# A change to a kernel

A Trainium2 kernel in raw Bass. Each change is traced through the code before it is run; then its result is given, and at the end why.

## The inputs

The reference program's inputs, by name, type and shape:

~~~text
L0_attn_x: float32 [8, 512, 256]
L0_attn_ln_w: float32 [2, 256]
L0_attn_ln_b: float32 [2, 256]
L0_attn_in_proj_w: float32 [2, 1160, 256]
L0_attn_conv_w: float32 [2, 640, 4]
L0_attn_conv_b: float32 [2, 640]
L0_attn_dt_bias: float32 [2, 8]
L0_attn_A_log: float32 [2, 8]
L0_attn_D: float32 [2, 8]
L0_attn_rms_w: float32 [2, 512]
L0_attn_out_proj_w: float32 [2, 256, 512]
L0_ffn_gate_w: float32 [256, 8]
L0_ffn_gate_b: float32 [8]
L0_ffn_w1: float32 [8, 256, 2048]
L0_ffn_b1: float32 [8, 2048]
L0_ffn_w2: float32 [8, 1024, 256]
L0_ffn_b2: float32 [8, 256]
~~~

## The kernel

This version passes the check below. Parts that the changes do not touch are left out, as marked.

~~~python
from contextlib import ExitStack
# ... lines 2 to 7 stand in the diff
ACT = mybir.ActivationFunctionType
AX = mybir.AxisListType
P = 128
NB, T, D = 8, 512, 256
NK = T // P
KD = D // P
NH, HD, DS = 8, 64, 64
DI = NH * HD
NCT = DI // P
NC = NCT + 1
TAPS = 4
DPROJ = 2 * DI + 2 * DS + NH
OX, OBC, ODT = DI, 2 * DI, 2 * DI + 2 * DS
EPS = 1e-5
NE, FF = 8, 1024
# ... lines 23 to 29 stand in the diff
NJ = (2 * NTOK) // P + NE - 1
NJ += -NJ % WB
NJT = NJ + WB
LG = NK
PLAIN = ["dt", "c4", "c0", "c1", "c2", "c3", "z0", "z1", "z2", "ln0", "ln1", "z3"]
# ... lines 35 to 40 stand in the diff
NCOUNT_Z = 2 * (NK - 1)
def at_least(eng, sem, count):
    if isinstance(count, int) and count <= 0:
        return
    eng.wait_ge(sem, count)
class Chain:
    def __init__(self, eng, sem, per, unit):
        self.eng, self.sem, self.base, self.per, self.n = eng, sem, per * unit, per, 0
    def link(self, ins):
        self.n += 1
        ins.then_inc(self.sem, 1)
        self.eng.wait_ge(self.sem, self.base + self.n)
    def close(self):
        assert self.n == self.per, (self.n, self.per)
class Step:
    def __init__(self, u, half, layer, parity, fills, half_base, first=False, last=False, s3=False):
        self.u, self.h, self.layer, self.q = u, half, layer, parity
        self.fills, self.hb = fills, half_base
        self.first, self.last, self.s3 = first, last, s3
        self.epilogue = isinstance(u, int) and u >= MAMBA_UNITS
        self.next_layer = 1 if (layer == 1 or (isinstance(u, int) and u == NB - 1)) else 0
    def fill(self, name):
        p = self.fills.index(name)
        return p % 2, self.hb + p // 2
# ... lines 65 to 71 left out
        self.u6, self.st = (NCOUNT_Z * self.u), st
# ... lines 73 to 80 left out
def schedule(eng, body, prologue, epilogue):
    prologue(Step(-1, -1, 0, 1, FIRST, 0))
    body(Step(0, 0, 0, 0, PLAIN, 7, first=True))
    with eng.Fori(0, 3) as i:
        for r in range(2):
            body(Step(2 * i + (1 + r), i + r, 0, (1 + r) % 2, PLAIN, 6 * (2 * i) + (13 + 6 * r)))
    body(Step(7, 3, 0, 1, PLAIN, 49))
    body(Step(8, 4, 1, 0, PLAIN, 55))
# ... lines 89 to 98 stand in the diff
    queue = nc.dram_tensor("queue", [DUMMY + 4 * P, D], F32, kind="Internal").ap()
    answer = nc.dram_tensor("answer", [NJ * P, D], F32, kind="Internal").ap()
    ctx = ExitStack()
    with ctx:
        def sb(name, shape, dt=F32):
            return ctx.enter_context(nc.sbuf_tensor(name, shape, dt))
        def sem(name):
            return ctx.enter_context(nc.semaphore(name))
        ident = sb("ident", [P, P])
        tri_le = sb("tri_le", [P, P])
        tri_gt = sb("tri_gt", [P, P])
        tri_lt = sb("tri_lt", [P, P])
        ones = sb("ones", [P, P])
        zeros = sb("zeros", [P, D])
        half_neg = sb("half_neg", [P, NK])
        iota_e = sb("iota_e", [P, NE])
        qbase = sb("qbase", [P, NE])
        route = sb("route", [P, NTILE, 4])
        count = sb("count", [P, NE])
        jrow = sb("jrow", [P, NJT])
# ... lines 119 to 124 stand in the diff
            at = [0]
            def carve(*shape, dt=F32):
# ... lines 127 to 132 stand in the diff
                if dt is not F32:
                    ap = ap.bitcast(dt)
                if len(shape) == 2:
                    ap = ap.rearrange("p (a b) -> p a b", a=shape[0])
                elif len(shape) == 3:
                    ap = ap.rearrange("p (a b c) -> p a b c", a=shape[0], b=shape[1])
                elif len(shape) == 4:
                    ap = ap.rearrange("p (a b c d) -> p a b c d", a=shape[0], b=shape[1], c=shape[2])
                return ap
# ... lines 142 to 161 stand in the diff
        decay, mix = carve(2, NH, P), carve(2, NH, P)
        cbm = carve(2, P)
        bs = carve(2, DS)
# ... lines 165 to 168 left out
        gT = carve(2, NCT, P)
        junk = carve(DI)
        ob = carve(2, NK, D)
        x1T = carve(KD, T)
# ... lines 173 to 179 left out
        gap, p2 = carve(NK), carve(NK)
        oh1, oh2, oh = carve(NK, NE), carve(NK, NE), carve(NK, NE)
# ... lines 182 to 194 stand in the diff
        rows_u = carve(NTILE, 2)
        nt, end = carve(NE), carve(NE)
        tcmp = carve(NE, NTILE)
# ... lines 198 to 205 stand in the diff
        fsum, fin = carve(2, LG, D), carve(2, LG, D)
        fst, fmv = carve(2, LG, 6), carve(2, LG, 2)
        fve, fsd, frs = carve(2, LG), carve(2, LG), carve(2, LG)
        pa = [ctx.enter_context(nc.psum_tensor(f"pa{i}", [P, T], F32)) for i in range(2)]
        pe_ = [ctx.enter_context(nc.psum_tensor(f"pe{i}", [P, T], F32)) for i in range(2)]
        pt = ctx.enter_context(nc.psum_tensor("pt", [P, T], F32))
        pm = ctx.enter_context(nc.psum_tensor("pm", [P, T], F32))
        py = ctx.enter_context(nc.psum_tensor("py", [P, T], F32))
        pz = ctx.enter_context(nc.psum_tensor("pz", [P, T], F32))
# ... lines 215 to 225 left out
        a_free = [sem("a_free0"), sem("a_free1")]
# ... lines 227 to 252 left out
        stored = [sem("stored0"), sem("stored1")]
# ... lines 254 to 259 left out
        scattered = [sem("scattered0"), sem("scattered1")]
        c_dve1, c_dve2, c_dve3 = sem("c_dve1"), sem("c_dve2"), sem("c_dve3")
        c_act, c_prep, c_pool = sem("c_act"), sem("c_prep"), sem("c_pool")
# ... lines 263 to 269 stand in the diff
        silu_done = [sem("silu_done0"), sem("silu_done1")]
        act_done = sem("act_done")
        o_full, o_ready = sem("o_full"), sem("o_ready")
        ans_out = [sem(f"ans_out{i}") for i in range(WB)]
# ... lines 274 to 282 left out
        GATE, VALUE = [pe_[0], pe_[1]], [pa[0], pa[1]]
# ... lines 284 to 289 left out
        def _(sp):
# ... lines 291 to 294 left out
            def load_hln(w):
# ... lines 296 to 299 left out
                if w < NB:
                    sp.dma_start(hln[:, q], rows(x, w)).then_inc(hln_in[q], 16)
                else:
                    b = min(w - NB, NB - 1)
                    sp.wait_ge(stored[b % 2], 16 * (b // 2 + 1) + 16)
                    sp.dma_start(hln[:, q], rows(h1, b)).then_inc(hln_in[q], 16)
# ... lines 306 to 329 left out
            for s in range(2):
                row = DUMMY + (2 + s) * P
                sp.dma_start(queue[row:row + P, :], zeros[:, :]).then_inc(stored[s], 16)
            for u in range(MAMBA_UNITS + 1):
                q = u % 2
                if u < MAMBA_UNITS:
                    at_least(sp, h_ready, u - 1)
                    if u >= 2:
                        sp.wait_ge(hx_out[q], 16 * (min(u - 2, NB - 2 + q) // 2 + 1))
                    sp.dma_start(hres[:, q], rows(x, u) if u < NB else rows(hx, u - NB)).then_inc(hres_in[q], 16)
                if 1 <= u <= NB:
                    sp.wait_ge(h_ready, u)
                    sp.dma_start(rows(h1, u - 1), ob[:, 1 - q]).then_inc(stored[1 - q], 16)
                    sp.wait_ge(hx_ready, u)
                    sp.dma_start(rows(hx, u - 1), hres[:, 1 - q]).then_inc(hx_out[1 - q], 16)
                if u > NB:
                    b = u - 1 - NB
                    sp.wait_ge(x1_ready, b + 1)
                    sp.dma_start(x1_rows[b * T:(b + 1) * T, :].rearrange("(k p) d -> p k d", p=P),
                                 x1b[:, 1 - q]).then_inc(stored[1 - q], 16)
                if u + 3 <= MAMBA_UNITS:
                    load_hln(u + 3)
            sp.wait_ge(plan_done, 1)
            for e in range(NE):
                end_e = sp.value_load(plan_i[0:1, 3 * NJT + e:3 * NJT + e + 1], min_val=0, max_val=NTOK)
                sp.dma_start(queue[bass.ds(end_e + e * QROWS, P), :], zeros[:, :]).then_inc(padded, 16)
            sp.wait_ge(padded, 16 * NE)
            for s in range(2):
                sp.wait_ge(scattered[s], 16 * 2 * NK * (NB // 2) + 16)
                sp.wait_ge(stored[s], 16 * NB + 16)
# ... lines 360 to 383 stand in the diff
                sp.dma_start(back[:, q], x1_rows[bass.ds((2 * i + q) * T, T), :].rearrange(
                    "(k p) d -> p k d", p=P)).then_inc(x1_back[q], 16)
            def store_out(i, q):
                sp.wait_ge(f_out, 2 * i + (q + 1))
                sp.sem_inc(hop, 1)
                sp.dma_start(out[bass.ds((2 * i + q) * T, T), :].rearrange("(k p) d -> p k d", p=P),
# ... lines 390 to 392 left out
            with sp.Fori(1, NB // 2) as i:
                for q in range(2):
                    sp.wait_ge(f_sum, 2 * i + (q - 1))
                    sp.sem_inc(hop, 1)
# ... lines 397 to 400 left out
            for q in range(2):
                sp.wait_ge(out_done[q], 16 * (NB // 2))
        @block.tensor
        def _(pe):
# ... lines 405 to 408 left out
            def s1_fill(st, name):
# ... lines 410 to 420 left out
                elif name == "dt":
                    if isinstance(v, int) and v == 0:
                        pe.wait_ge(a_free[0], 1)
                        pe.wait_ge(a_free[1], 1)
                    else:
                        pe.wait_ge(a_free[0], st.hb)
                        pe.wait_ge(a_free[1], st.hb - 1)
# ... lines 428 to 450 left out
            def s3_fill(st, name):
                w_q = 1 - st.q
                if name in ("t0", "t1"):
                    d = int(name[1])
                    if d == 0:
                        pe.wait_ge(x1_ready, st.u - NB)
# ... lines 457 to 460 left out
                elif name == "lg":
                    for n in ("t0", "t1"):
                        bank, before = st.fill(n)
                        pe.wait_ge(a_free[bank], before + 1)
# ... lines 465 to 470 left out
                else:
                    pe.wait_ge(oh_ready, st.u - NB)
# ... lines 473 to 536 left out
            def body(st):
                s1, s3 = not st.last, st.s3
                c = [Chunk(st, k) for k in range(NK + 1)]
                do_fills(st, ["dt", "c4", "c0"] * s1)
                chunk_b(c[0])
                chunk_a(c[1])
                chunk_c(c[0])
                do_fills(st, ["c1"] * s1)
                chunk_d(c[0])
                do_fills(st, ["c2"] * s1)
                chunk_b(c[1])
                chunk_a(c[2])
                chunk_c(c[1])
                do_fills(st, ["c3"] * s1)
                chunk_d(c[1])
                do_fills(st, ["t0", "t1"] * s3 + ["z0"] * s1)
                chunk_b(c[2])
                chunk_a(c[3])
                chunk_c(c[2])
                do_fills(st, ["lg"] * s3 + ["z1"] * s1)
                chunk_d(c[2])
                do_fills(st, ["z2"] * s1 + ["rk"] * s3)
                chunk_b(c[3])
                if s1:
                    chunk_a(c[4])
                chunk_c(c[3])
                do_fills(st, ["ln0", "ln1"] * s1)
                chunk_d(c[3])
                do_fills(st, ["z3"] * s1)
            def prologue(st):
                do_fills(st, FIRST)
                chunk_a(Chunk(st, NK))
# ... lines 569 to 612 stand in the diff
            def wait_fill(st, name):
                bank, before = st.fill(name)
                e.wait_ge(a_full[bank], before + 1)
                return bank, before
            def ln_out(st, name):
# ... lines 618 to 620 left out
                e.sem_inc(hop, 1)
                e.activation(uT[:, wq, d, :], pa[bank][:, :], ACT.Identity,
                             scale=lnw[:, bass.ds(w, 1), d], bias=lnb[:, bass.ds(w, 1), d]).then_inc(a_free[bank], 1)
# ... lines 624 to 631 left out
            def conv_first(st, c):
# ... lines 633 to 637 left out
                e.activation(acc[:, mq], pa[bank][:, :], ACT.Identity, scale=cw[:, l, ct, TAPS - 1:TAPS],
                             bias=cb[:, l, ct:ct + 1]).then_inc(acc_init, 1)
            def conv_tanh(st, c):
# ... lines 641 to 643 left out
                e.wait_ge(a_free[bank], before + 1)
                e.activation(th[:, mq], acc[:, mq], ACT.Tanh).then_inc(tanh_ready, 1)
            def z_tanh(st, k):
                bank, _ = wait_fill(st, f"z{k}")
                if k >= 2:
                    b2_, before = st.fill(f"z{k - 2}")
                    e.wait_ge(a_free[b2_], before + 1)
                e.activation(zt[:, k % 2], pa[bank][:, :], ACT.Tanh, scale=0.5).then_inc(zt_ready, 1)
            def softplus(st):
# ... lines 653 to 656 left out
                e.activation(l1, e1, ACT.Ln, bias=1.0).then_inc(sp_ln, 1)
            def chunk_a(c):
# ... lines 659 to 661 left out
                e.activation(xs[:, kq].rearrange("p h d -> p (h d)"), pt[:, :], ACT.Copy).then_inc(pt_free, 1)
                e.wait_ge(pm_full, c.use("a") + 1)
                e.activation(ex[:, kq].rearrange("p s h -> p (s h)"), CS, ACT.Exp)
                e.activation(bs[:, kq], BTR, ACT.Copy).then_inc(pm_read, 1)
# ... lines 666 to 670 left out
            def chunk_c(c):
# ... lines 672 to 677 left out
                e.activation(gT[:, kq].rearrange("p c t -> p (c t)"), pt[:, :], ACT.Copy).then_inc(pt_free, 1)
            def chunk_d(c):
                if c.k == 0:
                    e.wait_ge(stored[c.q], 16 * c.st.h + 16)
                e.wait_ge(pm_full, c.use("o") + 1)
                e.activation(ob[:, c.q, c.k, :], OUT, ACT.Copy).then_inc(pm_free, 1)
            def x1_out(st, d):
                bank, _ = wait_fill(st, f"t{d}")
                e.activation(x1T[:, d, :], pa[bank][:, :], ACT.Copy).then_inc(a_free[bank], 1)
            def gap_exp(st):
                e.wait_ge(gap_ready, st.u - NB)
                e.activation(p2, gap, ACT.Exp).then_inc(p2_ready, 1)
            def body(st):
                s1, s3 = not st.last, st.s3
# ... lines 692 to 755 left out
            def epilogue(st):
                x1_out(st, 0)
                x1_out(st, 1)
                gap_exp(st)
            e.wait_ge(params, 16 * N_PARAMS)
            e.activation(aneg, aneg, ACT.Exp).then_inc(c_prep, 1)
# ... lines 762 to 781 stand in the diff
            with e.Fori(1, NJ // WB) as i:
                for r in range(WB):
                    tile(i, r)
            with e.Fori(0, NB // 2) as i:
# ... lines 786 to 789 left out
        def _(dve):
            def ln_stats(w, hw, wq):
# ... lines 792 to 796 left out
                dve.sem_inc(hop, 1)
# ... lines 798 to 801 left out
                dve.tensor_scalar(ve, mv[:, :, 1], EPS, None, ALU.add).then_inc(ln_var, 1)
# ... lines 803 to 812 left out
            def dt_first(st):
# ... lines 814 to 817 left out
                ins.then_inc(a_free[bank], 1)
                dve.wait_ge(a_free[bank], st.fill("dt")[1] + 1)
# ... lines 820 to 826 left out
            def taps(st, c, ch):
# ... lines 828 to 837 left out
                ins.then_inc(a_free[bank], 1)
# ... lines 839 to 848 left out
            def z_gate(st, k):
# ... lines 850 to 852 left out
                dve.scalar_tensor_tensor(zs[:, vq, k, :], zt[:, k % 2], 1.0, pa[bank][:, :], ALU.add,
                                         ALU.mult).then_inc(a_free[bank], 1)
            def end_a(st):
                dve.wait_ge(ss_ready, 4 * st.u)
                dve.tensor_scalar(sve, ss[:, 1 - st.q], 1.0 / (4 * DI), EPS, ALU.mult, ALU.add).then_inc(sve_ready, 1)
            def end_b(st):
                wq = 1 - st.q
                dve.wait_ge(srs_ready, st.u)
                dve.wait_ge(pm_free, 8 * st.u + (0 if st.epilogue else 1))
# ... lines 862 to 885 left out
            def chunk_b2(c):
# ... lines 887 to 895 left out
                dve.tensor_tensor(y2[:, kq], py.rearrange("p (h d) -> p h d", h=NH), other[:, kq],
                                  ALU.add).then_inc(y_free, 1)
                if k < NK - 1:
# ... lines 899 to 902 left out
                    else:
                        dve.wait_ge(sd_ready, 2 * c.u + k)
                        dve.tensor_tensor(state[0:DS, kq], new, state_d[0:DS], ALU.add).then_inc(z_free, 1)
            def s3_stats(st):
# ... lines 907 to 912 left out
                dve.sem_inc(hop, 1)
# ... lines 914 to 916 left out
                dve.tensor_scalar(rve, rmv[:, :, 1], EPS, None, ALU.add).then_inc(r_var, 1)
                return ch
            def s3_apply(st):
                wq = 1 - st.q
                dve.wait_ge(r_rs, st.u - NB)
                before = st.h - 1 if wq == 1 else st.h
                dve.wait_ge(stored[wq], 16 * before + 16)
                dve.wait_ge(scattered[wq], 128 * (before - 4) + 16)
# ... lines 925 to 928 left out
            def s3_top(st, ch):
                bank, before = wait_fill(st, "lg")
                src = pa[bank][:, 0:NK * NE].rearrange("p (k e) -> p k e", k=NK)
                dve.tensor_tensor(logit, src, gb.unsqueeze(1).to_broadcast([P, NK, NE]), ALU.add).then_inc(a_free[bank], 1)
                dve.wait_ge(a_free[bank], before + 1)
                dve.sem_inc(hop, 1)
# ... lines 935 to 937 left out
                dve.sem_inc(hop, 1)
# ... lines 939 to 941 left out
                dve.tensor_tensor(gap, top8[:, :, 1], top8[:, :, 0], ALU.subtract).then_inc(gap_ready, 1)
                ch.link(dve.tensor_copy(top_f, top_i))
                iota = iota_e[:, :].unsqueeze(1).to_broadcast([P, NK, NE])
                dve.tensor_tensor(oh1, iota, top_f[:, :, 0].unsqueeze(2).to_broadcast([P, NK, NE]), ALU.is_equal)
                ch.link(dve.tensor_tensor(oh2, iota, top_f[:, :, 1].unsqueeze(2).to_broadcast([P, NK, NE]), ALU.is_equal))
                dve.tensor_tensor(oh, oh1, oh2, ALU.add).then_inc(oh_ready, 1)
            def s3_place(st, ch):
# ... lines 949 to 952 left out
                dve.wait_ge(p2_ready, st.u - NB)
# ... lines 954 to 959 left out
                dve.tensor_tensor(pos[:, 1:NK, :], rank[:, 1:NK, :], base[:, 0:NK - 1, :], ALU.add).then_inc(a_free[bank], 1)
                dve.wait_ge(a_free[bank], before + 1)
# ... lines 962 to 973 left out
            def body(st):
                s1, s3 = not st.last, st.s3
# ... lines 976 to 1054 left out
            def epilogue(st):
                end_a(st)
                end_b(st)
                ch3 = s3_stats(st)
                s3_apply(st)
                s3_top(st, ch3)
                s3_place(st, ch3)
# ... lines 1062 to 1076 left out
            schedule(dve, body, prologue, epilogue)
            at = [0]
            def step(ins):
                at[0] += 1
                ins.then_inc(c_plan, 1)
                dve.wait_ge(c_plan, at[0])
            def cells(ap, n=NJT):
# ... lines 1084 to 1090 stand in the diff
            step(dve.tensor_tensor(tcmp, cnt.unsqueeze(2).to_broadcast([P, NE, NTILE]),
                                   j128.unsqueeze(1).to_broadcast([P, NE, NTILE]), ALU.is_gt))
            step(dve.tensor_reduce(nt, tcmp, AX.X, ALU.add))
            step(dve.tensor_copy(end[0:1, 0:1], nt[0:1, 0:1]))
# ... lines 1095 to 1113 stand in the diff
                step(dve.tensor_tensor(behind, route[:, :, 2 + s].unsqueeze(2).to_broadcast([P, NTILE, NE - 1]),
                                       qbase[:, 1:NE].unsqueeze(1).to_broadcast([P, NTILE, NE - 1]), ALU.is_ge))
# ... lines 1116 to 1141 stand in the diff
                                          rows_u[:, bass.ds(LG * (2 * i + q), LG), s])
                ins.then_inc(idx_ready, 1)
            def finish(i, q, ahead):
# ... lines 1145 to 1147 left out
                dve.sem_inc(hop, 1)
# ... lines 1149 to 1163 left out
                dve.sem_inc(hop, 1)
# ... lines 1165 to 1167 left out
                dve.tensor_scalar(fve[:, q], fmv[:, q, :, 1], EPS, None, ALU.add).then_inc(f_var, 1)
# ... lines 1169 to 1177 left out
                dve.sem_inc(f_out, 1)
# ... lines 1179 to 1188 left out
        def _(pool):
            own = [0]
            def next_(ins):
                own[0] += 1
                ins.then_inc(c_pool, 1)
                pool.wait_ge(c_pool, own[0])
            next_(pool.memset(zeros[:, :], 0.0))
            for s in range(2):
                row = DUMMY + s * P
# ... lines 1198 to 1205 stand in the diff
            pool.tensor_scalar(qbase[:, :], jrow[:, 0:NE], float(QROWS), 0.0, ALU.mult, ALU.add)
            pool.tensor_scalar(count[:, :], jrow[:, 0:NE], float(QROWS), 0.0, ALU.mult, ALU.add)
            pool.affine_select(out=tri_le[:, :], in_=ones[:, :], compare_op=ALU.is_ge, fill=0.0, base=0,
                               pattern=[[1, P]], channel_multiplier=-1)
            pool.affine_select(out=tri_lt[:, :], in_=ones[:, :], compare_op=ALU.is_gt, fill=0.0, base=0,
                               pattern=[[1, P]], channel_multiplier=-1)
            pool.affine_select(out=tri_gt[:, :], in_=ones[:, :], compare_op=ALU.is_gt, fill=0.0, base=0,
                               pattern=[[-1, P]], channel_multiplier=1)
            next_(pool.affine_select(out=ident[:, :], in_=ones[:, :], compare_op=ALU.is_equal, fill=0.0, base=0,
                                     pattern=[[-1, P]], channel_multiplier=1))
# ... lines 1216 to 1221 stand in the diff
            def end(st):
                pool.wait_ge(sve_ready, st.u)
                pool.tensor_tensor(srs, sve, half_neg[:, :], ALU.pow).then_inc(srs_ready, 1)
            def add_x(st):
                wq = 1 - st.q
                pool.wait_ge(h_ready, st.u)
                pool.tensor_tensor(hres[:, wq], ob[:, wq], hres[:, wq], ALU.add).then_inc(hx_ready, 1)
            def rsqrt_x1(st):
                pool.wait_ge(r_var, st.u - NB)
                pool.tensor_tensor(rrs, rve, half_neg[:, :], ALU.pow).then_inc(r_rs, 1)
            def scatter(st, first, end_):
                wq = 1 - st.q
                if first == 0:
                    pool.wait_ge(slot_ready, st.u - NB)
                    pool.sem_inc(hop, 1)
                for m in range(first, end_):
                    pool.indirect_dma_start(queue, bass.IndirectOffsetOnAxis(ap=slot[:, wq, m:m + 1], axis=0),
                                            x1b[:, wq, m % NK, :], None).then_inc(scattered[wq], 16)
# ... lines 1240 to 1254 left out
            def gated(c):
                n, k, kq = c.n, c.k, c.kq
                if k > 0:
                    pool.wait_ge(z_free, c.u6 + 2 * k)
                    pool.wait_ge(xd_ready, n + 1)
                    pool.tensor_tensor(y1[:, kq], y1[:, kq], xd[:, kq], ALU.add).then_inc(ysum_ready, 1)
                pool.wait_ge(y_free, n + 1)
                before = {0: -1, 1: 1, 2: 3, 3: 5}[k]
                if isinstance(c.u, int) and c.u == 0 and k < 2:
                    before = 0
                at_least(pool, pt_free, 8 * c.u + before if before or k >= 2 else 0)
                pool.tensor_tensor(g[:, kq], y2[:, kq], zs[:, c.q, k].rearrange("p (h d) -> p h d", h=NH),
                                   ALU.mult).then_inc(g_ready, 1)
            def body(st):
# ... lines 1269 to 1274 stand in the diff
                    rsqrt_x1(st)
                if not st.first and not st.s3:
# ... lines 1277 to 1282 stand in the diff
                operands(c[3])
                gated(c[3])
                if not st.last:
                    operands(c[4])
                if st.s3:
                    scatter(st, 0, 2 * NK)
# ... lines 1289 to 1291 left out
            def epilogue(st):
                end(st)
                rsqrt_x1(st)
# ... lines 1295 to 1307 stand in the diff
                pool.wait_ge(idx_ready, 2 * i + (q + 1))
                if not first:
                    pool.wait_ge(f_sum, 2 * i + (q - 1))
                pool.sem_inc(hop, 1)
                for s, dst in enumerate((got1, got2)):
                    for k in range(LG):
                        m = s * LG + k
                        pool.indirect_dma_start(dst[:, q, k, :], None, answer,
                                                bass.IndirectOffsetOnAxis(ap=slot_c[:, q, m:m + 1], axis=0)
# ... lines 1317 to 1322 left out
def kernel(**inputs):
# ... lines 1324 to 1327 left out
    def get(name):
        return _np.asarray(inputs["L0_" + name])
# ... lines 1330 to 1332 left out
    def by_partition(a, tiles):
        return a.reshape(NE, tiles, P, -1).transpose(0, 2, 1, 3).reshape(NE, P, -1)
    laid = {
        "x": get("attn_x"),
        "w_in": get("attn_in_proj_w").transpose(0, 2, 1),
        "conv_w": columns(get("attn_conv_w"), NC),
        "conv_b": columns(get("attn_conv_b"), NC),
        "ln_w": columns(get("attn_ln_w"), KD),
        "ln_b": columns(get("attn_ln_b"), KD),
        "dt_bias": get("attn_dt_bias"),
        "a_log": get("attn_A_log"),
        "d_skip": get("attn_D"),
        "rms_w": columns(get("attn_rms_w"), NCT),
# ... lines 1346 to 1353 stand in the diff
    arrays, args = {}, []
    for name, a in laid.items():
        a = _np.ascontiguousarray(a)
        arrays[f"in_{name}"] = a
        args.append(nc.dram_tensor(f"in_{name}", a.shape, _mybir.dt.from_np(a.dtype), kind="ExternalInput").ap())
    args.append(nc.dram_tensor("out_0", (NTOK, D), F32, kind="ExternalOutput").ap())
    build(nc, *args)
    r = _run(nc, [arrays], core_ids=[0])
    return r.results[0]["out_0"].reshape(NB, T, D)
~~~

## The check

Each version is built for the chip and then run in the instruction-level simulator with its race detector on. The run must end, and the outputs must be finite and agree with the reference within bounds. A version can fail by a data race, a semaphore race, a deadlock, NaN or inf, wrong values, a read of memory that it has not written, or a refusal by the build. The simulator fills memory that was never written with NaN and refuses most reads of bytes that still belong to an earlier tile. The race detector takes semaphore waits and drains, with what follows from them, as order. Queue order serves between TensorE's matmuls and transposes, except in the row-tile case below; on another engine it does not order a compute instruction's write after an earlier compute instruction's read, whatever the distance. It also counts as data races, when nothing orders them, two engines on one PSUM bank and 32-partition quadrant, reads included; two matmuls from different row tiles of one tiling mode into one bank and quadrant; and two Pool instructions in which different Q7 cores both read or both write the same 16 partitions, the cores being counted from each operand's start partition. A wait on an engine's compute instruction covers its earlier compute instructions. Most reads of SBUF or PSUM bytes last written under another tensor's name are refused, padding included.

## Change 1, to the kernel above

~~~diff
--- before.py
+++ after.py
@@ -2,6 +2,7 @@
 import concourse.bass as bass
 from concourse import mybir
 F32 = mybir.dt.float32
+F16 = mybir.dt.float16
 I32 = mybir.dt.int32
 U32 = mybir.dt.uint32
 ALU = mybir.AluOpType
@@ -23,7 +24,9 @@
 NF = FF // P
 NTOK = NB * T
 NTILE = NTOK // P
-WEX = KD * 2 * FF + NF * D + 2 * NF
+W1N, W2N = KD * 2 * FF, NF * D
+WEX = W1N + W2N
+S1, S2 = 16.0, 32.0
 QROWS = NTOK + P
 DUMMY = NE * QROWS
 WB = 3
@@ -35,6 +38,7 @@
 WITH3 = ["dt", "c4", "c0", "c1", "c2", "c3", "t0", "t1", "z0", "lg", "z1", "z2", "rk", "ln0", "ln1", "z3"]
 FIRST = ["ln0", "ln1"] + PLAIN[:-3] + ["ln0n", "ln1n", "z3"]
 ONLY3 = ["t0", "t1", "lg", "rk"]
+LAST_HB = 109
 USES = {"a0": -1, "a1": 1, "o0": 2, "a2": 3, "o1": 4, "a3": 5, "o2": 6, "o3": 8}
 CONV_ORDER = ["c4", "c0", "c1", "c2", "c3"]
 MAMBA_UNITS = 2 * NB
@@ -89,10 +93,10 @@
     with eng.Fori(0, 3) as i:
         for r in range(2):
             body(Step(2 * i + (9 + r), i + (4 + r), 1, (1 + r) % 2, WITH3, 16 * i + (61 + 8 * r), s3=True))
-    body(Step(15, 7, 1, 1, ONLY3, 109, last=True, s3=True))
-    epilogue(Step(16, 8, 1, 0, ONLY3, 111, s3=True))
+    body(Step(15, 7, 1, 1, ONLY3, LAST_HB, last=True, s3=True))
+    epilogue(Step(16, 8, 1, 0, ONLY3, LAST_HB + 2, s3=True))
 def build(nc, x, w_in, conv_w, conv_b, ln_w, ln_b, dt_bias, a_log, d_skip, rms_w, w_out,
-          gate_w, gate_b, w_exp, b2, out):
+          gate_w, gate_b, w_exp, b1, b2, out):
     h1 = nc.dram_tensor("h1", [NB, T, D], F32, kind="Internal").ap()
     hx = nc.dram_tensor("hx", [NB, T, D], F32, kind="Internal").ap()
     x1_rows = nc.dram_tensor("x1_rows", [NTOK, D], F32, kind="Internal").ap()
@@ -119,6 +123,8 @@
         jdum = sb("jdum", [P, NJT])
         jrow_i = sb("jrow_i", [P, NJT], I32)
         jdum_i = sb("jdum_i", [P, NJT], I32)
+        sign_i = sb("sign_i", [P, NE], I32)
+        sign = sb("sign", [P, NE])
         ARENA = 49600
         arena = sb("arena", [P, ARENA])
         def carver():
@@ -127,6 +133,8 @@
                 n = 1
                 for s in shape:
                     n *= s
+                if dt is F16:
+                    n //= 2
                 ap = arena[:, at[0]:at[0] + n]
                 at[0] += n
                 assert at[0] <= ARENA, at[0]
@@ -142,20 +150,19 @@
             return carve
         carve = carver()
         win = carve(2, KD, DPROJ)
+        hln = carve(2, NK, D)
+        uT = carve(2, KD, T)
+        acc, th = carve(2, T), carve(2, T)
+        zt = carve(2, DI)
+        xcT = carve(2, NCT, T)
         wout = carve(2, NCT, D)
         cw, cb = carve(2, NC, TAPS), carve(2, NC)
         lnw, lnb = carve(MAMBA_UNITS + 1, KD), carve(MAMBA_UNITS + 1, KD)
         rmsw = carve(2, NCT)
         dtb, aneg, dsk = carve(2, NH), carve(2, NH), carve(2, NH)
         gw, gb = carve(KD, NE), carve(NE)
-        hln = carve(2, NK, D)
         hres = carve(2, NK, D)
-        x1b = carve(2, NK, D)
-        uT = carve(2, KD, T)
-        acc, th = carve(2, T), carve(2, T)
-        xcT = carve(2, NCT, T)
         bT, cT = carve(2, T), carve(2, T)
-        zt = carve(2, DI)
         zs = carve(2, NK, DI)
         tri_a = carve(2, NH, P)
         xs, dtx, xw, xd = carve(2, NH, HD), carve(2, NH, HD), carve(2, NH, HD), carve(2, NH, HD)
@@ -182,13 +189,17 @@
         pos, pick, base = carve(NK, NE), carve(2, NK, NE), carve(NK, NE)
         pw = carve(NK, 4)
         slot = carve(2, 2 * NK, dt=U32)
+        x1b = carve(2, NK, D)
         carve = carver()
-        wex = carve(WB, WEX)
-        b2b = carve(WB, D)
+        w_raw = carve(WEX)
+        w_split = carve(2, 2, WEX, dt=F16)
+        b1a, b1v = carve(NE, 2 * NF), carve(NE, NF)
+        b2a = carve(NE, D)
         xq = carve(WB, D)
-        xqT = carve(WB, KD, P)
+        xh, xl = carve(WB, KD, P, dt=F16), carve(WB, KD, P, dt=F16)
         sg = carve(2, 4, P)
-        act = carve(WB, NF, P)
+        glu = carve(2, 4 * P)
+        acth, actl = carve(WB, NF, P, dt=F16), carve(WB, NF, P, dt=F16)
         yt = carve(WB, D)
         cnt, moved = carve(NE), carve(NE - 1)
         behind, shift = carve(NTILE, NE - 1), carve(NTILE)
@@ -198,8 +209,8 @@
         j128 = carve(NTILE)
         cmp_, cmp_nt = carve(NJT, NE), carve(NJT, NE)
         ej, stj, usedj, tmpj = carve(NJT), carve(NJT), carve(NJT), carve(NJT)
-        plan_f = carve(3 * NJT + NE)
-        plan_i = carve(3 * NJT + NE, dt=I32)
+        plan_f = carve(3 * NJT + 2 * NE)
+        plan_i = carve(3 * NJT + 2 * NE, dt=I32)
         slot_c = carve(2, 2 * LG, dt=U32)
         wv = carve(2, LG, 4)
         back, got1, got2 = carve(2, LG, D), carve(2, LG, D), carve(2, LG, D)
@@ -263,7 +274,11 @@
         hop = sem("hop")
         plan_done = sem("plan_done")
         padded = sem("padded")
-        w_in_s = [sem(f"w_in{i}") for i in range(WB)]
+        w_raw_in = sem("w_raw_in")
+        w_have = sem("w_have")
+        bias_in = sem("bias_in")
+        xh_ready, x_done = sem("xh_ready"), sem("x_done")
+        c_glu = sem("c_glu")
         xq_in = [sem(f"xq_in{i}") for i in range(WB)]
         f_t_full, f_t_free = sem("f_t_full"), sem("f_t_free")
         f_full = [sem(f"f_full{i}") for i in range(4)]
@@ -360,24 +375,16 @@
             def load_rows(i, r):
                 row = sp.value_load(plan_i[0:1, bass.ds(WB * i + r, 1)], min_val=0, max_val=DUMMY + (WB - 1) * P)
                 sp.dma_start(xq[:, r % WB], queue[bass.ds(row, P), :]).then_inc(xq_in[r % WB], 16)
-            def load_weights(i, r):
-                e = sp.value_load(plan_i[0:1, bass.ds(WB * i + (r + NJT), 1)], min_val=0, max_val=NE - 1)
-                need = sp.value_load(plan_i[0:1, bass.ds(WB * i + (r + 2 * NJT), 1)], min_val=0, max_val=1)
-                sp.dma_start(wex[:, r], w_exp[bass.ds(e, 1)].rearrange("o p n -> (o p) n"),
-                             cond=(need > 0)).then_inc(w_in_s[r], 16)
-                sp.dma_start(b2b[:, r], b2[bass.ds(e, 1)].to_broadcast([P, D]),
-                             cond=(need > 0)).then_inc(w_in_s[r], 16)
             for r in range(WB):
                 load_rows(0, r)
-                load_weights(0, r)
-            with sp.Fori(1, NJ // WB) as i:
+            sp.dma_start(b1a, b1).then_inc(bias_in, 16)
+            sp.dma_start(b2a, b2.unsqueeze(0).to_broadcast([P, NE, D])).then_inc(bias_in, 16)
+            with sp.Fori(0, NJ // WB) as i:
                 for r in range(WB):
-                    sp.wait_ge(o_ready, WB * i + (r + 1 - WB))
+                    sp.wait_ge(o_ready, WB * i + (r + 2))
                     sp.sem_inc(hop, 1)
-                    load_weights(i, r)
-                    load_rows(i, r)
-            sp.wait_ge(o_ready, NJ + 1 - WB)
-            load_rows(NJ // WB, 0)
+                    sp.dma_start(answer[bass.ds((WB * i + r) * P, P), :], yt[:, r]).then_inc(ans_out[r], 16)
+                    load_rows(i + 1, r)
             for s in range(WB):
                 sp.wait_ge(ans_out[s], 16 * (NJ // WB))
             def load_back(i, q):
@@ -569,44 +576,63 @@
             pe.wait_ge(consts, N_CONSTS)
             pe.wait_ge(prepared, 1)
             schedule(pe, body, prologue, lambda st: do_fills(st, ONLY3))
+            def part(p, hl, first, n):
+                return w_split[:, bass.ds(p, 1), hl, first:first + n].rearrange("p a b -> p (a b)")
+            def parities(i):
+                v = pe.value_load(plan_i[0:1, bass.ds(i + 2 * NJT, 1)], min_val=0, max_val=15)
+                return [v % 2, (v // 2) % 2, (v // 4) % 2, v // 8]
             def turn(i, r):
                 b = r % WB
                 pe.wait_ge(xq_in[b], 16 * (i + (r // WB + 1)))
-                at_least(pe, f_t_free, WB * i + r)
+                at_least(pe, x_done, WB * i + r)
                 for d in range(KD):
                     ins = pe.transpose(pt[:, d * P:(d + 1) * P], xq[:, b, d * P:(d + 1) * P], ident[:, :])
                 ins.then_inc(f_t_full, 1)
-            def tile(i, r):
+            def hidden(i, r, p):
                 j = WB * i + r
-                w1 = wex[:, r, 0:KD * 2 * FF].rearrange("p (k n) -> p k n", k=KD)
-                w2 = wex[:, r, KD * 2 * FF:KD * 2 * FF + NF * D].rearrange("p (k n) -> p k n", k=NF)
-                pe.wait_ge(w_in_s[r], 32 * (i + 1))
-                pe.wait_ge(f_t_free, j + 1)
+                pe.wait_ge(x_done, j + 1)
+                pe.sem_inc(hop, 1)
                 for half in range(2):
-                    for bank, first, free in ((GATE[half], FF, 2 * half), (VALUE[half], 0, 2 * half + 1)):
-                        if free % 2 == 0:
+                    for bank, first, full in ((GATE[half], FF, 2 * half), (VALUE[half], 0, 2 * half + 1)):
+                        if full % 2 == 0:
                             at_least(pe, silu_done[half], j)
                         else:
                             at_least(pe, act_done, 2 * j - 1 + half)
+                        pe.sem_inc(hop, 1)
                         for f in range(4):
                             col = first + (4 * half + f) * P
-                            for d in range(KD):
-                                ins = pe.matmul(bank[:, f * P:(f + 1) * P], w1[:, d, col:col + P], xqT[:, r, d, :],
-                                                start=(d == 0), stop=(d == KD - 1))
-                        ins.then_inc(f_full[free], 1)
-                turn(i, r + 1)
-                at_least(pe, o_ready, j)
-                for f in range(NF):
-                    if f % 4 == 0:
-                        pe.wait_ge(act_done, 2 * j + 1 + f // 4)
-                    ins = pe.matmul(py[:, 0:D], act[:, r, f, :], w2[:, f, :], start=(f == 0), stop=(f == NF - 1))
+                            passes = [(hl, x, d) for d in range(KD) for hl, x in ((0, xh), (0, xl), (1, xh))]
+                            for n, (hl, x, d) in enumerate(passes):
+                                ins = pe.matmul(bank[:, f * P:(f + 1) * P], part(p, hl, d * 2 * FF + col, P),
+                                                x[:, r, d, :], start=(n == 0), stop=(n == len(passes) - 1))
+                        ins.then_inc(f_full[full], 1)
+            def result(i, r, p):
+                b = r % WB
+                pe.wait_ge(o_ready, WB * i + (r + 1))
+                for half in range(2):
+                    pe.wait_ge(act_done, 2 * (WB * i + r) + half + 1)
+                    passes = [(hl, a, f) for f in range(4 * half, 4 * half + 4) for hl, a in ((0, acth), (0, actl), (1, acth))]
+                    for n, (hl, a, f) in enumerate(passes):
+                        ins = pe.matmul(py[:, 0:D], a[:, b, f, :], part(p, hl, W1N + f * D, D),
+                                        start=(half == 0 and n == 0), stop=(half == 1 and n == len(passes) - 1))
                 ins.then_inc(o_full, 1)
             turn(0, 0)
+            pe.wait_ge(plan_done, 1)
+            pe.sem_inc(hop, 1)
+            p = parities(0)
             for r in range(WB):
-                tile(0, r)
+                hidden(0, r, p[r])
+                turn(0, r + 1)
+                if r > 0:
+                    result(0, r - 1, p[r - 1])
             with pe.Fori(1, NJ // WB) as i:
+                p = parities(i)
                 for r in range(WB):
-                    tile(i, r)
+                    hidden(i, r, p[r])
+                    turn(i, r + 1)
+                    result(i - 1 if r == 0 else i, (r - 1) % WB, p[(r - 1) % 4])
+            p = parities(NJ // WB)
+            result(NJ // WB - 1, WB - 1, p[3])
         @block.scalar
         def _(act_e):
             e = act_e
@@ -762,20 +788,25 @@
             e.wait_ge(prepared, 1)
             schedule(e, body, prologue, epilogue)
             def rows_out(i, r):
+                ex_ = e.value_load(plan_i[0:1, bass.ds(WB * i + (r + NJT), 1)], min_val=0, max_val=NE - 1)
+                e.wait_ge(w_have, ex_ + 1)
                 e.wait_ge(f_t_full, WB * i + (r + 1))
-                e.activation(xqT[:, r % WB].rearrange("p d t -> p (d t)"), pt[:, 0:KD * P], ACT.Copy).then_inc(f_t_free, 1)
+                e.activation(xh[:, r % WB].rearrange("p d t -> p (d t)"), pt[:, 0:KD * P], ACT.Copy).then_inc(xh_ready, 1)
             def tile(i, r):
                 j = WB * i + r
-                b1 = wex[:, r, WEX - 2 * NF:WEX]
+                ex_ = e.value_load(plan_i[0:1, bass.ds(WB * i + (r + NJT), 1)], min_val=0, max_val=NE - 1)
                 for half in range(2):
                     e.wait_ge(f_full[2 * half], j + 1)
                     at_least(e, act_done, 2 * j - 1 + half)
+                    e.sem_inc(hop, 1)
                     for f in range(4):
                         ff = NF + 4 * half + f
                         ins = e.activation(sg[:, half, f, :], GATE[half][:, f * P:(f + 1) * P], ACT.Silu,
-                                           bias=b1[:, ff:ff + 1])
+                                           bias=b1a[:, bass.ds(ex_, 1), ff], scale=1.0 / S1)
                     ins.then_inc(silu_done[half], 1)
                 rows_out(i, r + 1)
+            e.wait_ge(plan_done, 1)
+            e.wait_ge(bias_in, 32)
             rows_out(0, 0)
             for r in range(WB):
                 tile(0, r)
@@ -1084,7 +1115,7 @@
                 return ap.unsqueeze(2).to_broadcast([1, n, NE])
             jr, jd = jrow[0:1, :], jdum[0:1, :]
             row_f, e_f = plan_f[0:1, 0:NJT], plan_f[0:1, NJT:2 * NJT]
-            need_f, len_f = plan_f[0:1, 2 * NJT:3 * NJT], plan_f[0:1, 3 * NJT:3 * NJT + NE]
+            par_f, len_f = plan_f[0:1, 2 * NJT:3 * NJT], plan_f[0:1, 3 * NJT:3 * NJT + NE]
             step(dve.tensor_scalar(j128, jrow[:, 0:NTILE], float(P), None, ALU.mult))
             step(dve.tensor_tensor(cnt, count[:, :], qbase[:, :], ALU.subtract))
             dve.tensor_copy(len_f, cnt[0:1, :])
@@ -1095,19 +1126,26 @@
             for e in range(1, NE):
                 step(dve.tensor_tensor(end[0:1, e:e + 1], end[0:1, e - 1:e], nt[0:1, e:e + 1], ALU.add))
             step(dve.tensor_tensor(cmp_[0:1], cells(jr), end[0:1].unsqueeze(1).to_broadcast([1, NJT, NE]), ALU.is_ge))
-            dve.tensor_reduce(ej[0:1], cmp_[0:1], AX.X, ALU.add)
+            dve.tensor_reduce(e_f, cmp_[0:1, :, 0:NE - 1], AX.X, ALU.add)
+            dve.tensor_scalar(usedj[0:1], cmp_[0:1, :, NE - 1], -1.0, 1.0, ALU.mult, ALU.add)
             step(dve.tensor_tensor(cmp_nt[0:1], cmp_[0:1], nt[0:1].unsqueeze(1).to_broadcast([1, NJT, NE]), ALU.mult))
             dve.tensor_reduce(stj[0:1], cmp_nt[0:1], AX.X, ALU.add)
-            dve.tensor_scalar(usedj[0:1], ej[0:1], float(NE), None, ALU.is_lt)
-            step(dve.tensor_scalar(e_f, ej[0:1], float(NE - 1), None, ALU.min))
+            step(dve.tensor_tensor(cmp_[0:1], cmp_[0:1], sign[0:1, :].unsqueeze(1).to_broadcast([1, NJT, NE]), ALU.mult))
+            step(dve.tensor_reduce(ej[0:1], cmp_[0:1, :, 0:NE - 1], AX.X, ALU.add))
+            NG = NJT // WB
+            par, packed = ej[0:1].rearrange("p (g r) -> p g r", r=WB), par_f[:, 0:NG]
+            step(dve.tensor_copy(packed, par[:, :, 0]))
+            for m in range(1, WB):
+                step(dve.scalar_tensor_tensor(packed, par[:, :, m], float(1 << m), packed, ALU.mult, ALU.add))
+            step(dve.scalar_tensor_tensor(packed[:, 1:NG], par[:, 0:NG - 1, WB - 1], float(1 << WB), packed[:, 1:NG],
+                                          ALU.mult, ALU.add))
             step(dve.tensor_tensor(tmpj[0:1], jr, stj[0:1], ALU.subtract))
             step(dve.tensor_scalar(tmpj[0:1], tmpj[0:1], float(P), None, ALU.mult))
-            step(dve.scalar_tensor_tensor(tmpj[0:1], ej[0:1], float(QROWS), tmpj[0:1], ALU.mult, ALU.add))
+            step(dve.scalar_tensor_tensor(tmpj[0:1], e_f, float(QROWS), tmpj[0:1], ALU.mult, ALU.add))
             step(dve.tensor_tensor(tmpj[0:1], tmpj[0:1], jd, ALU.subtract))
             step(dve.tensor_tensor(tmpj[0:1], tmpj[0:1], usedj[0:1], ALU.mult))
-            dve.tensor_tensor(row_f, tmpj[0:1], jd, ALU.add)
-            dve.memset(need_f[:, 0:WB], 1.0)
-            step(dve.tensor_tensor(need_f[:, WB:NJT], e_f[:, WB:NJT], e_f[:, 0:NJT - WB], ALU.not_equal))
+            dve.tensor_copy(plan_f[0:1, 3 * NJT + NE:3 * NJT + 2 * NE], end[0:1, :])
+            step(dve.tensor_tensor(row_f, tmpj[0:1], jd, ALU.add))
             dve.tensor_copy(plan_i[0:1, :], plan_f[0:1, :]).then_inc(plan_done, 1)
             step(dve.tensor_scalar(moved, nt[:, 0:NE - 1], float(P), -float(QROWS), ALU.mult, ALU.add))
             for s in range(2):
@@ -1116,26 +1154,61 @@
                 step(dve.tensor_tensor(behind, behind, moved.unsqueeze(1).to_broadcast([P, NTILE, NE - 1]), ALU.mult))
                 step(dve.tensor_reduce(shift, behind, AX.X, ALU.add))
                 step(dve.tensor_tensor(rows_u[:, :, s], route[:, :, 2 + s], shift, ALU.add))
-            def tile(i, r, first):
+            dve.wait_ge(bias_in, 32)
+            dve.tensor_scalar(b1v, b1a[:, :, 0:NF], S1, None, ALU.mult).then_inc(c_glu, 1)
+            dve.sem_inc(o_ready, 1)
+            def rows_low(i, r):
+                dve.wait_ge(xh_ready, WB * i + (r + 1))
+                dve.tensor_tensor(xl[:, r % WB].rearrange("p d t -> p (d t)"), pt[:, 0:KD * P],
+                                  xh[:, r % WB].rearrange("p d t -> p (d t)"), ALU.subtract).then_inc(x_done, 1)
+            def gated(i, r):
                 j = WB * i + r
-                b1 = wex[:, r, WEX - 2 * NF:WEX]
+                ex_ = dve.value_load(plan_i[0:1, bass.ds(WB * i + (r + NJT), 1)], min_val=0, max_val=NE - 1)
                 for half in range(2):
                     dve.wait_ge(f_full[2 * half + 1], j + 1)
                     dve.wait_ge(silu_done[half], j + 1)
+                    dve.sem_inc(hop, 1)
                     for f in range(4):
                         ff = 4 * half + f
-                        ins = dve.scalar_tensor_tensor(act[:, r, ff, :], VALUE[half][:, f * P:(f + 1) * P],
-                                                       b1[:, ff:ff + 1], sg[:, half, f, :], ALU.add, ALU.mult)
-                    ins.then_inc(act_done, 1)
-                dve.wait_ge(o_full, j + 1)
+                        ins = dve.scalar_tensor_tensor(glu[:, half, f * P:(f + 1) * P], VALUE[half][:, f * P:(f + 1) * P],
+                                                       b1v[:, bass.ds(ex_, 1), ff], sg[:, half, f, :],
+                                                       ALU.add, ALU.mult)
+                    ins.then_inc(c_glu, 1)
+                    dve.wait_ge(c_glu, 4 * j + 2 * half + 2)
+                    high = acth[:, r, 4 * half:4 * half + 4].rearrange("p f t -> p (f t)")
+                    dve.tensor_copy(high, glu[:, half]).then_inc(c_glu, 1)
+                    dve.wait_ge(c_glu, 4 * j + 2 * half + 3)
+                    dve.tensor_tensor(actl[:, r, 4 * half:4 * half + 4].rearrange("p f t -> p (f t)"), glu[:, half],
+                                      high, ALU.subtract).then_inc(act_done, 1)
+            def result(i, r, first):
+                b = r % WB
+                ex_ = dve.value_load(plan_i[0:1, bass.ds(WB * i + (r + NJT), 1)], min_val=0, max_val=NE - 1)
+                dve.wait_ge(o_full, WB * i + (r + 1))
                 if not first:
-                    dve.wait_ge(ans_out[r], 16 * i)
-                dve.tensor_tensor(yt[:, r], py[:, 0:D], b2b[:, r], ALU.add).then_inc(o_ready, 1)
+                    dve.wait_ge(ans_out[b], 16 * i)
+                dve.sem_inc(hop, 1)
+                dve.scalar_tensor_tensor(yt[:, b], py[:, 0:D], 1.0 / (S1 * S2),
+                                         b2a[:, bass.ds(ex_, 1), :].rearrange("p o d -> p (o d)"),
+                                         ALU.mult, ALU.add).then_inc(o_ready, 1)
+            rows_low(0, 0)
             for r in range(WB):
-                tile(0, r, True)
-            with dve.Fori(1, NJ // WB) as i:
+                gated(0, r)
+                rows_low(0, r + 1)
+                if r > 0:
+                    result(0, r - 1, True)
+            gated(1, 0)
+            rows_low(1, 1)
+            result(0, WB - 1, True)
+            for r in range(1, WB):
+                gated(1, r)
+                rows_low(1, r + 1)
+                result(1, r - 1, False)
+            with dve.Fori(2, NJ // WB) as i:
                 for r in range(WB):
-                    tile(i, r, False)
+                    gated(i, r)
+                    rows_low(i, r + 1)
+                    result(i - 1 if r == 0 else i, (r - 1) % WB, False)
+            result(NJ // WB - 1, WB - 1, False)
             def slots(i, q):
                 for s in range(2):
                     ins = dve.tensor_copy(slot_c[:, q, s * LG:(s + 1) * LG],
@@ -1198,8 +1271,10 @@
                 pool.dma_start(queue[row:row + P, :], zeros[:, :]).then_inc(scattered[s], 16)
             next_(pool.memset(ones[:, :], 1.0))
             pool.memset(half_neg[:, :], -0.5)
+            pool.iota(sign_i[:, :], [[0, NE // 2], [-2, 2]], base=1, channel_multiplier=0)
             pool.iota(jrow_i[:, :], [[1, NJT]], base=0, channel_multiplier=0)
             next_(pool.iota(jdum_i[:, :], [[0, NJT // WB], [P, WB]], base=DUMMY, channel_multiplier=0))
+            pool.tensor_copy(sign[:, :], sign_i[:, :])
             pool.tensor_copy(jrow[:, :], jrow_i[:, :])
             next_(pool.tensor_copy(jdum[:, :], jdum_i[:, :]))
             pool.tensor_copy(iota_e[:, :], jrow[:, 0:NE])
@@ -1216,6 +1291,21 @@
             pool.sem_inc(consts, 1)
             def by_head(ap):
                 return ap.unsqueeze(2).to_broadcast([ap.shape[0], NH, HD])
+            def load_weights(e):
+                pool.dma_start(w_raw, w_exp[e]).then_inc(w_raw_in, 16)
+            def split(e, first, end_):
+                p, q = e % 2, WEX // 4
+                for n in range(first, end_):
+                    pieces = [(n * q, (n + 1) * q)] if not n * q < W1N < (n + 1) * q else [(n * q, W1N), (W1N, (n + 1) * q)]
+                    for a, b in pieces:
+                        scale = S1 if b <= W1N else S2
+                        raw, high, low = w_raw[:, a:b], w_split[:, p, 0, a:b], w_split[:, p, 1, a:b]
+                        pool.tensor_scalar(high, raw, scale, 0.0, ALU.mult, ALU.add)
+                        next_(pool.tensor_scalar(raw, raw, scale, 0.0, ALU.mult, ALU.add))
+                        ins = pool.tensor_tensor(low, raw, high, ALU.subtract)
+                    if n == 3:
+                        next_(ins)
+                        pool.sem_inc(w_have, 1)
             def rsqrt_ln(w):
                 pool.wait_ge(ln_var, w + 1)
                 pool.tensor_tensor(rs, ve, half_neg[:, :], ALU.pow).then_inc(ln_rs, 1)
@@ -1269,6 +1359,10 @@
                 c = [Chunk(st, k) for k in range(NK + 1)]
                 if not st.first:
                     end(st)
+                if st.last:
+                    for s in range(2):
+                        pool.wait_ge(a_free[s], LAST_HB)
+                    load_weights(0)
                 gated(c[0])
                 operands(c[1])
                 if st.s3:
@@ -1277,6 +1371,9 @@
                     add_x(st)
                 gated(c[1])
                 operands(c[2])
+                if st.last:
+                    pool.wait_ge(w_raw_in, 16)
+                    split(0, 0, 4)
                 if not st.last:
                     rsqrt_ln(st.u + 2)
                 gated(c[2])
@@ -1295,13 +1392,19 @@
                 scatter(st, 0, 2 * NK)
             rsqrt_ln(0)
             schedule(pool, body, prologue, epilogue)
-            def tile(i, r):
-                pool.wait_ge(o_ready, WB * i + (r + 1))
-                pool.sem_inc(hop, 1)
-                pool.dma_start(answer[bass.ds((WB * i + r) * P, P), :], yt[:, r]).then_inc(ans_out[r], 16)
-            with pool.Fori(0, NJ // WB) as i:
-                for r in range(WB):
-                    tile(i, r)
+            for e in range(1, NE):
+                if e == 1:
+                    pool.wait_ge(plan_done, 1)
+                    for s in range(2):
+                        pool.wait_ge(scattered[s], 16 * 2 * NK * (NB // 2) + 16)
+                        pool.wait_ge(stored[s], 16 * NB + 16)
+                load_weights(e)
+                if e >= 2:
+                    end_e = pool.value_load(plan_i[0:1, 3 * NJT + NE + e - 2:3 * NJT + NE + e - 1], min_val=0, max_val=NJ)
+                    pool.wait_ge(o_ready, end_e + 1)
+                    pool.sem_inc(hop, 1)
+                pool.wait_ge(w_raw_in, 16 * (e + 1))
+                split(e, 0, 4)
             for s in range(WB):
                 pool.wait_ge(ans_out[s], 16 * (NJ // WB))
             def gather(i, q, first):
@@ -1346,8 +1449,8 @@
         "w_out": get("attn_out_proj_w").transpose(0, 2, 1),
         "gate_w": get("ffn_gate_w"),
         "gate_b": get("ffn_gate_b"),
-        "w_exp": _np.concatenate([by_partition(get("ffn_w1"), KD), by_partition(get("ffn_w2"), NF),
-                                  get("ffn_b1").reshape(NE, 2 * NF, P).transpose(0, 2, 1)], axis=2),
+        "w_exp": _np.concatenate([by_partition(get("ffn_w1"), KD), by_partition(get("ffn_w2"), NF)], axis=2),
+        "b1": get("ffn_b1").reshape(NE, 2 * NF, P).transpose(2, 0, 1),
         "b2": get("ffn_b2"),
     }
     nc = _bacc.Bacc("TRN2", target_bir_lowering=False, num_devices=1)
~~~

### Trace

1. The diff in order.
- F16 is added. WEX becomes 4096 + 2048 = 6144, with S1 = 16, S2 = 32 and LAST_HB = 109.
- `sign_i` and `sign` are new SBUF tensors, and F16 is supported in `carve`.
- Phase-1 arena: `hln`, `uT`, `acc`, `th`, `zt`, `xcT` move forward and `x1b` moves last.
- Phase-2 arena: `w_raw`, `w_split`, `b1a`, `b1v`, `b2a`, `xh`, `xl`, `glu`, `acth`, `actl`.
- New semaphores: `w_raw_in`, `w_have`, `bias_in`, `xh_ready`, `x_done`, `c_glu`.
- SP loads rows and biases and now stores `answer`.
- PE runs three fp16 passes per product into the `pe_`, `pa` and `py` banks, and defers `result` by one tile.
- ACT copies the high half of rows, and DVE makes the low halves, the plan parities and the output.
- Pool loads each expert's weights into `w_raw` and splits them. The host packs `b1` apart.

2. Arena offsets in fp32 words.
- Phase 1: `win` 0–4640, `hln` to 6688, `uT` to 8736, `acc`/`th` to 10784, `zt` to 11808, `xcT` to 15904, `wout` to 17952, small parameters to 18150, `hres` to 20198.
- Phase 2: `w_raw` 0–6144, `w_split` parity 0 6144–12288, parity 1 12288–18432.
- The remaining phase-2 buffers end at 41093. `x1b` starts no lower than 36966 + 1024 + 512 + 2048 + 1024 = 41574, so scatters still reading `x1b` are not overwritten by DVE's plan buffers.
- The phase-1 total is only a permutation of the old one. Space is fine.

3. Does `load_weights(0)` in unit 15 overwrite live data? Pool first waits `a_free[s] >= LAST_HB`. Fills per bank: 7 + 8·6 = 55 before unit 8, 61 after it, and 61 + 6·8 = 109 at unit 15. So every `win`, `uT` and `hln` fill has been evacuated. The last fills are `ln1` (ACT, bank 0) and `z3` (DVE, bank 1), and each increment covers that engine's earlier work, including reads of `th` and `zt`. Parity 0 reaches 12288, which lies in `xcT` half 0 (11808–13856), while unit 15 has parity 1. The lines that use `xcT` are left out, but on that indexing the overlay is clear.

4. Expert 1 writes parity 1 over `wout` and the parameters. `pool.wait_ge(plan_done, 1)` plus the `scattered` and `stored` waits come first, and the plan follows all of unit 15's output. Closed.

5. `split` on Pool, first trip: e = 0, n = 0, a = 0, b = 1536, scale 16. The lines are
`pool.tensor_scalar(high, raw, scale, ...)`, then
`next_(pool.tensor_scalar(raw, raw, scale, ...))`, then
`ins = pool.tensor_tensor(low, raw, high, ALU.subtract)`.
The first reads `w_raw[:, 0:1536]` and the second writes the same bytes. Is there a wait between them? `next_` attaches its increment to the second instruction and waits after it, so it orders only the third. The first has no increment, and nothing waits on it before the write is issued. The check does not accept queue order on Pool for a write after an earlier read. This is an unordered write after read, repeated in every piece of all eight experts. The Trainium skill's "GPSIMD Engine Reference" likewise says completion gates only what waits on an instruction's semaphore and does not hold back the next Pool instruction.

6. Could Pool's core-by-core work excuse it? Both operands start at partition 0, so each core handles its own share, and real values may well come out right. The stated detector takes waits and drains as order and gives no exemption for equal addresses. The finding stands.

7. The rest of `split`: the third instruction reads `raw` and `high` after the wait. The next piece touches other columns. At n = 3, `next_(ins)` covers all earlier Pool work before `w_have` and before the next expert's DMA into `w_raw`. The piece from 3072 to 4608 is cut at 4096 for the scales. Correct.

8. DVE plan: `e_f` and `usedj` read `cmp_`, then `step(cmp_nt)` waits, and only later is `cmp_` rewritten. NJ = 72, NJT = 75, NG = 25. Signs 1, −1 over the first seven ends give the parity. Bit 3 holds the previous group's tile 2, which matches `p[(r - 1) % 4]` at r = 0. `parities(24)` reads cell 174, which is written. Cells 175–224 of `plan_f` are copied although not newly written. They sit at 30410–30460 in old `dtx`/`xw`, under the same arena name, and are never used. Harmless.

9. `c_glu`: `b1v` gives 1. Tile j half 0 waits 4j + 2 and 4j + 3, and half 1 waits 4j + 4 and 4j + 5, matching two increments per half. Reuse of `glu` is covered because `f_full` for tile j follows PE's wait on `act_done >= 2j - 1 + half`.

10. `o_ready` starts with `dve.sem_inc(o_ready, 1)`, so after result j it is j + 2. SP waits 3i + r + 2, and PE waits j + 1 before rewriting `py`. At i = 23, SP loads rows 72–74, within 75; row 72 gives `xq_in[0]` = 16·25, which `turn(23, 3)` needs. DVE's `ans_out` waits for tile 3i + b are 16·i, matching the earlier stores.

11. PSUM: ACT reads `pt`, then DVE reads it after `xh_ready`, then PE rewrites it after `x_done`. There is no bank overlap. fp16 operands on both matmul sides are legal, and the scales cancel through `scale=1.0 / S1` and `1.0 / (S1 * S2)`.

12. Deadlock: if expert e−1 had one tile j, DVE's `rows_low(j + 1)` would need `w_have` of expert e, while Pool's split of e waits for result(j−1), which DVE runs later. That is a cycle. With 8192 assignments over 8 experts, about eight tiles each is expected, so this needs extreme imbalance; the input is not shown.

13. Ranking: the unordered overwrite of `w_raw` is met first, in unit 15, on every schedule. The deadlock depends on data and comes later. The forecast is that the race detector stops the run at the in-place scaling in `split`.

Verdict before the run: it fails with a data race (chance of passing: 14 in 100).

### Result

The version passed the check.

## Why change 1 passed

A near version was refused by the build:

~~~text
ValueError: I-13433: Engine Pool is invalid for TensorScalarPtr instruction. Must be DVE. A scalar_tensor_tensor runs only on the Vector engine (DVE), and the compiler refuses the program. Use nc.vector.scalar_tensor_tensor
  line 1389, in _: schedule(pool, body, prologue, epilogue)
  line 96, in schedule: body(Step(15, 7, 1, 1, ONLY3, LAST_HB, last=True, s3=True))
  line 1371, in body: split(0, 0, 4)
  line 1301, in split: ins = pool.scalar_tensor_tensor(low, raw, scale, high, ALU.mult, ALU.subtract)
~~~

From that version to this one (the hunks that bear on the fault; 9 others are left out):

~~~diff
--- before.py
+++ after.py
@@ -1293,11 +1297,11 @@
                 p, q = e % 2, WEX // 4
                 for n in range(first, end_):
-                    at, scale = slice(n * q, (n + 1) * q), (S1 if n < W1N * 4 // WEX else S2)
                     pieces = [(n * q, (n + 1) * q)] if not n * q < W1N < (n + 1) * q else [(n * q, W1N), (W1N, (n + 1) * q)]
                     for a, b in pieces:
                         scale = S1 if b <= W1N else S2
                         raw, high, low = w_raw[:, a:b], w_split[:, p, 0, a:b], w_split[:, p, 1, a:b]
-                        next_(pool.tensor_scalar(high, raw, scale, 0.0, ALU.mult, ALU.add))
-                        ins = pool.scalar_tensor_tensor(low, raw, scale, high, ALU.mult, ALU.subtract)
+                        pool.tensor_scalar(high, raw, scale, 0.0, ALU.mult, ALU.add)
+                        next_(pool.tensor_scalar(raw, raw, scale, 0.0, ALU.mult, ALU.add))
+                        ins = pool.tensor_tensor(low, raw, high, ALU.subtract)
                     if n == 3:
                         next_(ins)
~~~

The riskiest place is the split of the fp32 weights. The near version computed `low` with `pool.scalar_tensor_tensor(low, raw, scale, high, ALU.mult, ALU.subtract)`, and the build refused it: "Must be DVE". That rule comes from the message. This version scales in place with `next_(pool.tensor_scalar(raw, raw, scale, 0.0, ALU.mult, ALU.add))` and then runs `pool.tensor_tensor(low, raw, high, ALU.subtract)`, two forms that Pool accepts. The wait in `next_` also covers the earlier write of `high`, so both inputs of the subtraction are ready. The scales 16 and 32 are powers of two.

The in-place write follows a read of the same bytes with no wait between. The run reported no race. On the chip, the GPSIMD page says that core k starts instruction N+1 only once its share of N is finished. Both operands start at partition 0, so the same core reads and then overwrites its own partitions. Read literally, the stated check, which gives Pool queue order no force for a write after a read, disagrees with this run. Nothing printed says why the detector accepts it; the writer's own read of those bytes may be what it tracks (likely, not shown).

`next_(ins)` at `n == 3` orders the last reads before `w_have` and the next load.

The trace in hindsight. Step 5 went wrong. It called the in-place scaling "an unordered write after read" and applied the check's wording as certain. It cited the GPSIMD page for one half only: the same passage says each core finishes its share before starting the next instruction. Step 6 noticed that each core handles its own share, then dismissed it because the detector "gives no exemption for equal addresses", which was an inference. The partition starts and the identical `raw` slices were printed and supported safety on the chip; the detector's acceptance was not derivable with certainty. Step 13 therefore rested its forecast on an unproved race.

Recounting steps 2, 3, 8, 9 and 10 confirms their numbers. Step 12's second fault is in the passing version: DVE runs `rows_low` before `result`, ACT waits on `w_have`, and Pool waits for `end_e + 1`. One of experts 1 to 6 with a single tile after a used expert, or an empty one between used experts, closes that cycle; expert 0 with a single tile does not, since Pool waits on `o_ready` only from `e >= 2`. This is not run; the test's routing evidently avoids it.

To carry over. When a Pool instruction rewrites in place what the previous Pool instruction read, compare start partitions and slices: on the chip each core finishes its own share first, so only a different core's partitions are at risk. When work is moved to Pool, check that each instruction form is allowed there.
